# Decoder layer with rotary self-attention, cross-attention and routed expert MLP

A Trainium2 kernel in raw Bass, and a series of changes to it. Each change is traced through the code, then its result is given.

The kernel works through eight chunks of 512 tokens, two per iteration, and each iteration has four phases: self-attention for both chunks, then cross-attention for both. While one phase runs its four attention units, the engines prepare the projections of the next phase as a list of items that alternate between two PSUM banks. `p_mm` counts the items the tensor engine has written and `p_read` counts, per bank, the items read out; `place` turns an item into both counts. The scalar engine takes the exponentials and most copies, the vector engine the maxima, rotations, norms and residuals, and gpsimd the low halves of the fp16 split and the row sums. Afterwards the tokens are sorted by expert, run through the expert MLP in tiles, and added back into `x2`, with every cross-engine order set by explicit semaphore counts.

## The inputs

The reference program's inputs, by name, type and shape:

~~~text
x: float32 [64, 64, 128]
ctx_1024: float32 [64, 64, 128]
mask_BxSxS2_if1: int32 [64, 64, 64]
L0_attn_wq: float32 [128, 128]
L0_attn_bq: float32 [128]
L0_attn_wk: float32 [128, 128]
L0_attn_bk: float32 [128]
L0_attn_wv: float32 [128, 128]
L0_attn_bv: float32 [128]
L0_attn_wo: float32 [128, 128]
L0_attn_bo: float32 [128]
L0_xattn_qw: float32 [128, 128]
L0_xattn_qb: float32 [128]
L0_xattn_kw: float32 [128, 128]
L0_xattn_kb: float32 [128]
L0_xattn_vw: float32 [128, 128]
L0_xattn_vb: float32 [128]
L0_xattn_ow: float32 [128, 128]
L0_xattn_ob: float32 [128]
L0_ffn_centroids: float32 [8, 128]
L0_ffn_ln_g: float32 [8, 128]
L0_ffn_ln_b: float32 [8, 128]
L0_ffn_w1: float32 [8, 512, 128]
L0_ffn_b1: float32 [8, 512]
L0_ffn_w2: float32 [8, 128, 512]
L0_ffn_b2: float32 [8, 128]
~~~

## The kernel

This version passes the check below. Parts that the changes do not touch are left out, as marked.

~~~python
import concourse.bass as bass
from concourse import mybir
from contextlib import ExitStack
B, S, D, H = 64, 64, 128, 16
HD = D // H
E, F = 8, 512
P = 128
T = B * S
NT = T // P
CHUNK = 512
UNITS = CHUNK // P
SEQS = CHUNK // S
NCH = T // CHUNK
GROUPS = 4
GH = H // GROUPS
PAIRS = H // 2
STK = 96
FC = F // P
FT = 40
EPS = 1e-5
MASKED = -2.0 ** 40
SCALE = HD ** -0.5
WCOLS = F + F + FC + D
PH = 4
ITERS = NCH // 2
C_ID, C_TRI, C_COS, C_SIN = 0, 128, 256, 320
C_MASK = 384
C_RANK = 388
C_SEG = 396
C_IOTA = C_SEG + E * NT
C_END = C_IOTA + FT
(WQ, WQR, WK, WKR, WV, WO, XQ, XK, XV, XO) = range(10)
def decoder_layer(nc, x, ctx_in, mask_q, mask_k, wts, bias_cols, bv_cols, bo_rows, consts, centro, ln_g, ln_b,
                  w1t, w2t, b1c, b2, out):
    f32, f16, bf16, i32 = mybir.dt.float32, mybir.dt.float16, mybir.dt.bfloat16, mybir.dt.int32
    ALU, ACT, AX = mybir.AluOpType, mybir.ActivationFunctionType, mybir.AxisListType
    es = ExitStack()
    with es:
        def sb(name, shape, dt=f32):
            return es.enter_context(nc.sbuf_tensor(name, shape, dt))
        def sem(name):
            return es.enter_context(nc.semaphore(name))
        xs_dram = nc.dram_tensor("sorted_in", (FT * P, D), f32, kind="Internal").ap()
        ys_dram = nc.dram_tensor("sorted_out", (FT * P, D), f32, kind="Internal").ap()
# ... lines 45 to 96 left out
        def late_sb(i, *dims):
            size = 1
            for d in dims:
                size *= d
            got, late[i] = late[i][:, 0:size], late[i][:, size:]
            return got if len(dims) == 1 else got.rearrange("p (a b) -> p a b", a=dims[0])
# ... lines 103 to 135 left out
        bank = [es.enter_context(nc.psum_tensor(f"bank{i}", [P, 512], f32)) for i in range(8)]
# ... lines 137 to 145 left out
        xn_ok, xb_ok = sem("xn_ok"), sem("xb_ok")
        p_mm, p_read = sem("p_mm"), [sem("p_read0"), sem("p_read1")]
        rope_ok, hi_ok, lo_ok = sem("rope_ok"), sem("hi_ok"), sem("lo_ok")
        kbd_ok = sem("kbd_ok")
        a_mm, mx_ok, b_mm, exp_ok, pv_mm = sem("a_mm"), sem("mx_ok"), sem("b_mm"), sem("exp_ok"), sem("pv_mm")
        rden_ok, on_ok, ot_mm, ot_ok, wo_mm, res_ok = (sem("rden_ok"), sem("on_ok"), sem("ot_mm"), sem("ot_ok"),
                                                       sem("wo_mm"), sem("res_ok"))
        b1_mm, b1_ok = sem("b1_mm"), sem("b1_ok")
        mv3_own, mv3_ok, r_own, r_ok = sem("mv3_own"), sem("mv3_ok"), sem("r_own"), sem("r_ok")
        xl_ok = sem("xl_ok")
        xhat_ok, base_ok = sem("xhat_ok"), sem("base_ok")
        route, amax_ok, sig_ok, oh_ok, rank_mm, rank_ok, et_ok = (sem("route"), sem("amax_ok"), sem("sig_ok"), sem("oh_ok"),
                                                                  sem("rank_mm"), sem("rank_ok"), sem("et_ok"))
        zeroed, scattered, scaled = sem("zeroed"), sem("scattered"), sem("scaled")
        wb_in = [sem(f"wb_in{r}") for r in range(4)]
        xt_in = [sem(f"xt_in{r}") for r in range(4)]
        yt_out = [sem(f"yt_out{r}") for r in range(4)]
        xtT_mm, xtT_ok, h_mm, relu_act, relu_dve, y_mm, y_ok = (sem("xtT_mm"), sem("xtT_ok"), sem("h_mm"), sem("relu_act"),
                                                                sem("relu_dve"), sem("y_mm"), sem("y_ok"))
        yg_in = [sem(f"yg_in{c}") for c in range(NT // 4)]
        out_ok, out_done = sem("out_ok"), sem("out_done")
        B1_COL = H * (HD + 1)
        FU = 8
        wflat = wpack[:, :, :].rearrange("p e c -> p (e c)")
        START = 1
        EXP0, PV0 = 2, 4
        XT0, RELU0, Y0 = 2, 2, 4
        STEPS_SELF = [[[], []], [["T"], ["K", "Kr"]], [["Q", "Qr"], ["L", "SK0", "SK1", "SK2", "SK3"]],
                      [["A", "SQ0", "SQ1", "SQ2", "SQ3"], ["V0", "V1"]]]
        STEPS_CROSS = [[[], []], [["T", "C"], ["K"]], [["Q"], ["SK0", "SK1", "SK2", "SK3"]],
                       [["SQ0", "SQ1", "SQ2", "SQ3"], ["V0", "V1"]]]
        SELF_ITEMS = [n for step in STEPS_SELF for part in step for n in part]
        CROSS_ITEMS = [n for step in STEPS_CROSS for part in step for n in part]
        def items(k):
            return SELF_ITEMS if k % PH < 2 else CROSS_ITEMS
        def step_items(k, u, after):
            return (STEPS_SELF if k % PH < 2 else STEPS_CROSS)[u][after]
        BODY_USES = 2 * len(SELF_ITEMS) + 2 * len(CROSS_ITEMS)
        def finish_place(it, k, name):
            if isinstance(it, int) and it == ITERS - 1:
                return PH, {"L": "T", "A": "K"}[name] if k < PH else {"L": "Kr", "A": "Q"}[name]
            return k + 1, name
        def finished(it, k):
            return it * 2 + (k - 2)
        def place(k, item):
            return sum(len(items(j)) for j in range(k)) + items(k).index(item)
        def pbank(k, item):
            return place(k, item) % 2
        def written(it, k, item):
            return it * BODY_USES + (place(k, item) + 1)
        def earlier_read(it, k, item):
            return it * (BODY_USES // 2) + place(k, item) // 2
        def read_out(it, k, item):
            return it * (BODY_USES // 2) + (place(k, item) // 2 + 1)
        block = es.enter_context(nc.Block())
        @block.sync
        def _(sp):
            def load_x(row, k):
                sp.dma_start(xin[k % 2][:, :, :],
                             x[bass.ds(row, CHUNK), :].rearrange("(u p) d -> p u d", p=P)).then_inc(x_in[k % 2], 16)
            def load_ctx(row, k):
                sp.dma_start(cin[k % 2][:, :, :],
                             ctx_in[bass.ds(row, CHUNK), :].rearrange("(u p) d -> p u d", p=P)).then_inc(c_in[k % 2], 16)
            def load_masks(row, k):
                for side, m in enumerate((mask_q, mask_k)):
                    sp.dma_start(mraw[k % 2][:, side, :, :],
                                 m[bass.ds(row, CHUNK), :].rearrange("(u p) s -> p u s", p=P)).then_inc(m_in[k % 2], 16)
            sp.dma_start(cst[:, :], consts).then_inc(w_in, 16)
            load_x(0 * CHUNK, 0)
            sp.dma_start(w[:, :, :], wts.rearrange("n i o -> i n o")).then_inc(w_in, 16)
# ... lines 216 to 246 left out
            def load_tile(tile, r):
                row = sp.snap(tile * P)
                expert = sp.value_load(et[0:1, bass.ds(tile, 1)], min_val=0, max_val=E - 1)
                col = sp.snap(expert * WCOLS)
                sp.dma_start(xt[r][:, :], xs_dram[bass.ds(row, P), :]).then_inc(xt_in[r], 16)
                sp.dma_start(wb[r][:, :], wflat[:, bass.ds(col, WCOLS)]).then_inc(wb_in[r], 16)
            def store_and_load(i, last):
                for j in range(FU):
                    sp.wait_ge(y_ok, i * FU + (j + 1 + Y0))
                    sp.dma_start(ys_dram[bass.ts(i * FU + j, P), :], yt[j % 4][:, :]).then_inc(yt_out[j % 4], 16)
                    if not (last and j + 4 >= FU):
                        load_tile(i * FU + (j + 4), j % 4)
# ... lines 259 to 268 left out
        @block.tensor
        def _(pe):
            def item(it, k, name):
                if name in "LA":
                    if k > PH - 1:
                        (transpose_rows if name == "L" else affinity)(it, k - 1)
                    else:
                        pe.wait_ge(p_read[pbank(k, name)], earlier_read(it, k, name))
                        pe.sem_inc(p_read[pbank(k, name)], 1)
                        pe.wait_ge(p_mm, written(it, k, name) - 1)
                        pe.sem_inc(p_mm, 1)
                    return
                par, bk = k % 2, bankP[pbank(k, name)]
                if place(k, name) > 1 or k > 0:
                    pe.wait_ge(p_read[pbank(k, name)], earlier_read(it, k, name))
                self_attn = k % PH < 2
                src = xnT if self_attn else cxT
                if name == "T":
                    pe.wait_ge(xn_ok, it * PH + (k + 1))
                    for u in range(UNITS):
                        last = nc.tensor.transpose(bk[:, u * P:(u + 1) * P], xn[:, u, :], ident)
                elif name == "C":
                    pe.wait_ge(c_in[par], it * 16 + 16)
                    for u in range(UNITS):
                        last = nc.tensor.transpose(bk[:, u * P:(u + 1) * P], cin[par][:, u, :], ident)
                elif name[0] == "S":
                    part, g = "KQ".index(name[1]), int(name[2])
                    if g == 0:
                        pe.wait_ge(hi_ok, it * (PH * 2) + (k * 2 + part + 1))
                        pe.wait_ge(lo_ok, it * (PH * 2) + (k * 2 + part + 1))
                    for hl, halves in enumerate((phi[part], plo[part])):
                        last = nc.tensor.matmul(bk[0:STK, :], sel16[:, part, hl, g, :], halves[:, :], start=hl == 0, stop=hl == 1)
                elif name in ("V0", "V1"):
                    for j in range(4):
                        seq = 4 * int(name[1]) + j
                        last = nc.tensor.matmul(bk[:, j * D:(j + 1) * D], src[:, seq, :, :].rearrange("p a s -> p (a s)"),
                                                w[:, WV if self_attn else XV, :], start=True, stop=True)
                else:
                    if name == "K":
                        for n in ("T",) if self_attn else ("T", "C"):
                            pe.wait_ge(p_read[pbank(k, n)], read_out(it, k, n))
                    wi = {"Q": WQ, "Qr": WQR, "K": WK, "Kr": WKR}[name] if self_attn else {"Q": XQ, "K": XK}[name]
                    last = nc.tensor.matmul(bk[:, :].rearrange("p (b s) -> p b s", b=SEQS), w[:, wi, :], (xnT if name[0] == "Q" else src)[:, :, 0, :], start=True, stop=True)
                last.then_inc(p_mm, 1)
            UB = PH * UNITS
            def bank_for(it, k, name):
                kk, nm = finish_place(it, k, name)
                pe.wait_ge(p_read[pbank(kk, nm)], earlier_read(it, kk, nm))
                return bankP[pbank(kk, nm)]
            def transpose_rows(it, k):
                bk = bank_for(it, k, "L")
                pe.wait_ge(xl_ok, finished(it, k))
                for u in range(UNITS):
                    last = nc.tensor.transpose(bk[:, u * P:(u + 1) * P], xl[:, u, :], ident)
                last.then_inc(p_mm, 1)
            def affinity(it, k):
                bk = bank_for(it, k, "A")
                kl, nl = finish_place(it, k, "L")
                pe.wait_ge(p_read[pbank(kl, nl)], read_out(it, kl, nl))
                for u in range(UNITS):
                    last = nc.tensor.matmul(bk[:, u * E:(u + 1) * E], xlT[:, u, :], cT[:, :], start=True, stop=True)
                last.then_inc(p_mm, 1)
            def scores(it, k, u):
                par = k % 2
                if u == 0 and k % PH > 1:
                    pe.wait_ge(madd_ok, it * 2 + (k - 1))
                if u == 0:
                    pe.wait_ge(kbd_ok, it * (PH * GH) + (k + 1) * GH)
                    for name in ("SQ2", "SQ3"):
                        pe.wait_ge(p_read[pbank(k, name)], read_out(it, k, name))
                for h in range(2):
                    if k > 0 or u > 0:
                        pe.wait_ge(mx_ok, it * 2 * UB + (2 * (k * UNITS + u) - 1 + h))
                    cross = k % PH > 1
                    if cross:
                        nc.tensor.matmul(bankA[h][:, :], idb[:, :], madd[par][:, 0, u, :].unsqueeze(1).broadcast_to([P, 8, S]),
                                         start=True, stop=False, skip_group_check=True)
                    for gl in range(2):
                        g = 2 * h + gl
                        for b in range(2):
                            tok = slice(u * P + b * S, u * P + (b + 1) * S)
                            last = nc.tensor.matmul(
                                bankA[h][b * S:(b + 1) * S, gl * 256:(gl + 1) * 256], qs[par][:, g, tok],
                                kbd[par][:, g, 2 * u + b, :, :].rearrange("p s t -> p (s t)"), start=not cross, stop=True, skip_group_check=cross)
                    last.then_inc(a_mm, 1)
            def scores_t(it, k, u, b):
                par = k % 2
                if b == 0:
                    pe.wait_ge(mx_ok, it * 2 * UB + 2 * (k * UNITS + u + 1))
                pe.wait_ge(exp_ok, it * 2 * UB + (2 * (k * UNITS + u) + b - 1 + EXP0))
                tok = slice(u * P + b * S, u * P + (b + 1) * S)
                for pr in range(PAIRS):
# ... lines 361 to 368 left out
                if k % PH > 1:
                    last = nc.tensor.matmul(bankB[b][:, :], dupid[b][:, :, :].rearrange("p a s -> p (a s)"),
                                            madd[par][:, 1, u, :].unsqueeze(1).broadcast_to([P, PAIRS, S]),
                                            start=False, stop=True, skip_group_check=True)
                last.then_inc(b_mm, 1)
            def attend(it, k, u):
                par = k % 2
                if u == 0:
                    for name in ("V0", "V1"):
                        pe.wait_ge(p_read[pbank(k, name)], read_out(it, k, name))
                pe.wait_ge(on_ok, it * UB + (k * UNITS + u + START))
                for b in range(2):
                    pe.wait_ge(exp_ok, it * 2 * UB + (2 * (k * UNITS + u) + b + 1 + EXP0))
                    for pr in range(PAIRS):
                        last = nc.tensor.matmul(bankO[b * S:(b + 1) * S, pr * 18:(pr + 1) * 18],
                                                prob[(2 * u + b) % 4][:, pr * S:(pr + 1) * S],
                                                v9[par][:, 2 * u + b, pr, :, :].rearrange("p a d -> p (a d)"), start=True, stop=True)
                    last.then_inc(pv_mm, 1)
            def out_transpose(it, k, u):
                pe.wait_ge(on_ok, it * UB + (k * UNITS + u + 1 + START))
                pe.wait_ge(res_ok, it * UB + (k * UNITS + u + START))
                nc.tensor.transpose(bankY[:, 0:P], on[:, :, :].rearrange("p h d -> p (h d)"), ident).then_inc(ot_mm, 1)
            def out_project(it, k, u):
                pe.wait_ge(ot_ok, it * UB + (k * UNITS + u + 1))
                nc.tensor.matmul(bankY[:, P:2 * P], onT[:, :], w[:, WO if k % PH < 2 else XO, :],
                                 start=True, stop=True).then_inc(wo_mm, 1)
            pe.sem_inc(pv_mm, PV0)
            for s in (ot_mm, b_mm, h_mm):
# ... lines 397 to 415 left out
            def phase(it, k, last=False):
                for u in range(UNITS):
                    ahead = not last
                    scores_t(it, k, u, 0)
                    if k or u:
                        out_transpose(it, *((k, u - 1) if u else (k - 1, UNITS - 1)))
                    scores_t(it, k, u, 1)
                    if k or u:
                        out_project(it, *((k, u - 1) if u else (k - 1, UNITS - 1)))
                    if last and u == 3:
                        affinity(it, k)
                    for name in step_items(k + 1, u, 0) if ahead else ():
                        item(it, k + 1, name)
                    if ahead or u < UNITS - 1:
                        scores(it, k + (u + 1) // UNITS, (u + 1) % UNITS)
                    attend(it, k, u)
                    if last and u == 2:
                        transpose_rows(it, k)
                    for name in step_items(k + 1, u, 1) if ahead else ():
                        item(it, k + 1, name)
            phase(0, 0)
            with pe.Fori(0, ITERS - 1) as it:
                for k in range(1, PH + 1):
                    phase(it, k)
            for k in range(1, PH):
                phase(ITERS - 1, k, k == PH - 1)
            out_transpose(ITERS - 1, PH - 1, UNITS - 1)
            out_project(ITERS - 1, PH - 1, UNITS - 1)
# ... lines 444 to 447 left out
            nc.tensor.matmul(bankP[1][:, 0:E * NT], ones[:, :], oh[:, :, :].rearrange("p e t -> p (e t)"),
                             start=True, stop=True).then_inc(rank_mm, 1)
            pe.wait_ge(rank_ok, 1)
            def up_t(i, j):
                pe.wait_ge(xt_in[j % 4], i * (FU // 4 * 16) + (j // 4 + 1) * 16)
                pe.wait_ge(xtT_ok, i * FU + (j - 1 + XT0))
                nc.tensor.transpose(bankA[j % 2][:, 0:P], xt[j % 4][:, :], ident).then_inc(xtT_mm, 1)
            def up(i, j):
                pe.wait_ge(xtT_ok, i * FU + (j + 1 + XT0))
                pe.wait_ge(wb_in[j % 4], i * (FU // 4 * 16) + (j // 4 + 1) * 16)
                pe.wait_ge(relu_act, i * FU + (j - 1 + RELU0))
                pe.wait_ge(relu_dve, i * FU + (j - 1 + Y0))
                for c in range(FC):
                    dst = (bankB, bankP)[c // 2][j % 2]
                    last = nc.tensor.matmul(dst[:, (c % 2) * P:(c % 2 + 1) * P], wb[j % 4][:, c * P:(c + 1) * P], xtT[j % 2][:, :],
                                            start=True, stop=True)
                last.then_inc(h_mm, 1)
            def down(i, j):
                pe.wait_ge(relu_act, i * FU + (j + 1 + RELU0))
                pe.wait_ge(relu_dve, i * FU + (j + 1 + Y0))
                pe.wait_ge(y_ok, i * FU + (j - 1 + Y0))
                dst = (bankO, bankY)[j % 2]
                for c in range(FC):
                    last = nc.tensor.matmul(dst[:, 0:D], hT[j % 2][:, c, :], wb[j % 4][:, F + c * P:F + (c + 1) * P],
                                            start=(c == 0), stop=(c == FC - 1))
                last.then_inc(y_mm, 1)
# ... lines 474 to 483 left out
        def _(act):
            UB = PH * UNITS
# ... lines 486 to 490 left out
            def copy_rows(it, k, name, dst):
                act.wait_ge(p_mm, written(it, k, name))
                nc.scalar.activation(dst[:, :, :, :], bankP[pbank(k, name)][:, :].rearrange("p (b s) -> p b s", b=SEQS)
                                     .unsqueeze(2).broadcast_to([P, SEQS, 2, S]), ACT.Copy).then_inc(p_read[pbank(k, name)], 1)
# ... lines 495 to 506 left out
            def values(it, k, name):
                bk, j = bankP[pbank(k, name)], int(name[1])
                if k > 0:
                    act.wait_ge(pv_mm, it * 2 * UB + ((k - 1) * 2 * UNITS + PV0))
                act.wait_ge(p_mm, written(it, k, name))
                src = bk[:, :].rearrange("p (b r t d) -> p b r t d", b=4, r=PAIRS, t=2)
                for t in range(2):
                    half = slice(t * S, (t + 1) * S)
                    ins = nc.scalar.activation(v9[k % 2][half, 4 * j:4 * j + 4, :, t, 0:HD], src[half, :, :, t, :], ACT.Copy)
                ins.then_inc(p_read[pbank(k, name)], 1)
            def stack(it, k, name):
                bk, g = bankP[pbank(k, name)], int(name[2])
                act.wait_ge(p_mm, written(it, k, name))
                nc.scalar.activation((ks if name[1] == "K" else qs[k % 2])[:, g, :], bk[0:STK, :], ACT.Copy)\
                    .then_inc(p_read[pbank(k, name)], 1)
            def copy_rows_t(it, k):
                kk, nm = finish_place(it, k, "L")
                act.wait_ge(p_mm, written(it, kk, nm))
                nc.scalar.activation(xlT[:, :, :].rearrange("p a d -> p (a d)"), bankP[pbank(kk, nm)][:, :], ACT.Copy)\
                    .then_inc(p_read[pbank(kk, nm)], 1)
            def exps(it, k, u, b):
                act.wait_ge(b_mm, it * 2 * UB + (2 * (k * UNITS + u) + b + 1 + START))
                act.wait_ge(pv_mm, it * 2 * UB + (2 * (k * UNITS + u) + b - 3 + PV0))
                nc.scalar.activation(prob[(2 * u + b) % 4][:, :], bankB[b][:, :], ACT.Exp, scale=SCALE).then_inc(exp_ok, 1)
            def copy_out_t(it, k, u):
                act.wait_ge(ot_mm, it * UB + (k * UNITS + u + 1 + START))
                nc.scalar.activation(onT[:, :], bankY[:, 0:P], ACT.Copy).then_inc(ot_ok, 1)
            def prepare(it, k, names):
                for name in names:
                    if name == "T":
                        copy_rows(it, k, name, xnT)
                    elif name == "C":
                        copy_rows(it, k, name, cxT)
                    elif name in ("K", "Q"):
                        high(it, k, 0 if name == "K" else 1)
                    elif name[0] == "S":
                        stack(it, k, name)
                    elif name == "L" and k > PH - 1:
                        copy_rows_t(it, k - 1)
                    elif name in ("V0", "V1"):
                        values(it, k, name)
# ... lines 548 to 551 left out
            def expert_rows(it, k):
                for u in range(UNITS):
                    ins = nc.scalar.activation(
                        xhat[:, bass.ds(it * (2 * UNITS) + ((k - 3) * UNITS + u), 1), :].rearrange("p a d -> p (a d)"),
                        xl[:, u, :], ACT.Copy, scale=r2[:, u:u + 1])
                ins.then_inc(xhat_ok, 1)
            def phase(it, k, last=False):
                for u in range(UNITS):
                    ahead = not last
                    exps(it, k, u, 0)
                    if ahead and u == 2:
                        prepare(it, k + 1, ["K"])
                    if k or u:
                        copy_out_t(it, *((k, u - 1) if u else (k - 1, UNITS - 1)))
                    exps(it, k, u, 1)
                    if last and u == 2:
                        copy_rows_t(it, k)
                    if ahead:
                        prepare(it, k + 1, [n for after in range(2) for n in step_items(k + 1, u, after) if n != "K"])
                    if k > 2 and u == 3:
                        expert_rows(it, k)
            phase(0, 0)
            with act.Fori(0, ITERS - 1) as it:
                for k in range(1, PH + 1):
                    phase(it, k)
            for k in range(1, PH):
                phase(ITERS - 1, k, k == PH - 1)
            copy_out_t(ITERS - 1, PH - 1, UNITS - 1)
            copy_rows_t(ITERS - 1, PH)
            expert_rows(ITERS - 1, PH)
            act.wait_ge(amax_ok, 1)
            nc.scalar.activation(alpha[:, :], amax[:, :], ACT.Exp, scale=-1.0).then_inc(sig_ok, 1)
            with act.Fori(0, FT // FU) as i:
                for j in range(FU):
                    act.wait_ge(xtT_mm, i * FU + (j + 1))
                    act.wait_ge(h_mm, i * FU + (max(j - 1, 0) + START))
                    nc.scalar.activation(xtT[j % 2][:, :], bankA[j % 2][:, 0:P], ACT.Copy).then_inc(xtT_ok, 1)
                    act.wait_ge(h_mm, i * FU + (j + 1 + START))
                    act.wait_ge(y_mm, i * FU + (j - 1 + Y0))
                    for c in range(2):
                        ins = nc.scalar.activation(hT[j % 2][:, c, :], bankB[j % 2][:, c * P:(c + 1) * P], ACT.Relu,
                                                   bias=wb[j % 4][:, 2 * F + c:2 * F + c + 1])
                    ins.then_inc(relu_act, 1)
        @block.vector
        def _(dve):
            UB = PH * UNITS
# ... lines 598 to 602 left out
            for i in range(2):
                for t in range(2):
                    ins = nc.vector.memset(v9[i][t * S:(t + 1) * S, :, :, t, HD], 1.0)
            ins.then_inc(v9_ok, 1)
            nc.vector.memset(sel16[:, :, :, :, :], 0.0).then_inc(sel_zero, 1)
            nc.vector.memset(ones[:, :], 1.0).then_inc(setup_dve, 1)
            dve.wait_ge(w_in, 80)
            nc.vector.tensor_scalar(negid[:, :], ident, -1.0, None, ALU.mult).then_inc(setup_dve, 1)
            nc.vector.tensor_copy(idb[:, :], ident).then_inc(setup_dve, 1)
            for b in range(2):
# ... lines 613 to 621 left out
            def rows(k, u):
                return (xin if k % PH < 2 else x1)[k % 2][:, u, :]
            def row_stats(it, k, u):
                if k % PH < 2:
                    if u == 0:
                        dve.wait_ge(x_in[k % 2], it * 16 + (k // PH + 1) * 16)
                else:
                    dve.wait_ge(res_ok, it * UB + ((k - 2) * UNITS + u + 1 + START))
                ins = nc.vector.bn_stats(stats[:, u, :], rows(k, u))
                if u == UNITS - 1:
                    ins.then_inc(ln_own, 1)
            def moments(it, k):
                dve.wait_ge(ln_own, it * PH + (k + 1))
                nc.vector.memset(scratch[:, 0:1], 0.0).then_inc(spare, 1)
                for u in range(UNITS):
                    ins = nc.vector.bn_aggr(mv[:, u, :], stats[:, u, :])
                ins.then_inc(ln_stats, 1)
            def norm(it, k):
                if k > 0:
                    dve.wait_ge(p_mm, written(it, k - 1, "T"))
                dve.wait_ge(rstd_ok, it * PH + (k + 1))
                for u in range(UNITS):
                    ins = nc.vector.tensor_scalar(xn[:, u, :], rows(k, u), mv[:, u, 0:1], rstd[:, u:u + 1], ALU.subtract, ALU.mult)
                ins.then_inc(xn_ok, 1)
            def rotate(it, k, name):
                part = 0 if name[0] == "K" else 1
                if name in ("K", "Q") and k > 0:
                    dve.wait_ge(lo_ok, it * (PH * 2) + (2 * k - 1 + part))
                dve.wait_ge(p_mm, written(it, k, name))
                rot = len(name) > 1
                bi = {"Q": 0, "Qr": 1, "K": 2, "Kr": 3}[name]
                col = C_SIN if rot else C_COS
                nc.vector.scalar_tensor_tensor(
                    (t_sin if rot else p32)[part][:, :].rearrange("p (b s) -> p b s", b=SEQS),
                    bankP[pbank(k, name)][:, :].rearrange("p (b s) -> p b s", b=SEQS), bcol[:, bi:bi + 1],
                    cst[:, col:col + S].unsqueeze(1).broadcast_to([P, SEQS, S]), ALU.add, ALU.mult).then_inc(p_read[pbank(k, name)], 1)
            def mask_terms(it, k):
                dve.wait_ge(m_in[k % 2], it * 32 + 32)
                dve.wait_ge(b_mm, it * 2 * UB + ((k - 1) * 2 * UNITS + START))
                nc.vector.tensor_scalar(madd[k % 2][:, :, :, :], mraw[k % 2][:, :, :, :], 0.0, MASKED, ALU.is_equal, ALU.mult)\
                    .then_inc(madd_ok, 1)
            def mask_keys(it, k):
                for name in ("SK2", "SK3"):
                    dve.wait_ge(p_read[pbank(k, name)], read_out(it, k, name))
                if k > 0:
                    dve.wait_ge(b_mm, it * 2 * UB + ((k - 1) * 2 * UNITS + START))
                for s in range(GH):
                    nc.vector.tensor_scalar(kbd[k % 2][:, :, :, s, :], ks[:, :, :].rearrange("p g (b t) -> p g b t", b=SEQS), cst[0:STK, C_MASK + s:C_MASK + s + 1],
                                            None, ALU.mult).then_inc(kbd_ok, 1)
            def maxima(it, k, u):
                if k > 0 or u > 0:
                    dve.wait_ge(b_mm, it * 2 * UB + (2 * (k * UNITS + u) - 2 + START))
                for h in range(2):
                    dve.wait_ge(a_mm, it * 2 * UB + (2 * (k * UNITS + u) + h + 1))
                    nc.vector.tensor_reduce(mx[u % 2][:, 8 * h:8 * h + 8], bankA[h][:, :].rearrange("p (h t) -> p h t", t=S),
                                            AX.X, ALU.max).then_inc(mx_ok, 1)
            def normalise(it, k, u):
                dve.wait_ge(pv_mm, it * 2 * UB + (2 * (k * UNITS + u) + 2 + PV0))
                o9 = bankO[:, 0:H * 9].rearrange("p (h d) -> p h d", h=H)
                nc.vector.reciprocal(rden[:, :], o9[:, :, HD]).then_inc(rden_ok, 1)
                dve.wait_ge(rden_ok, it * UB + (k * UNITS + u + 1))
                dve.wait_ge(ot_mm, it * UB + (k * UNITS + u + START))
                nc.vector.tensor_tensor(on[:, :, :], o9[:, :, 0:HD], rden[:, :].unsqueeze(2).broadcast_to([P, H, HD]),
                                        ALU.mult).then_inc(on_ok, 1)
            def residual(it, k, u):
                dve.wait_ge(wo_mm, it * UB + (k * UNITS + u + 1))
                if u == 0:
                    dve.wait_ge(xb_ok, it * PH + (k + 1))
                if k % PH < 2:
                    dst = x1[k % 2][:, u, :]
                else:
                    dst = x2[:, bass.ds(it * (2 * UNITS) + ((k % 2) * UNITS + u), 1), :].rearrange("p a d -> p (a d)")
                nc.vector.tensor_tensor(dst, bankY[:, P:2 * P], xb[k % 2][:, u, :], ALU.add).then_inc(res_ok, 1)
            for u in range(UNITS):
                row_stats(0, 0, u)
            moments(0, 0)
            norm(0, 0)
            for name in ("K", "Kr", "Q", "Qr"):
                rotate(0, 0, name)
            mask_keys(0, 0)
            maxima(0, 0, 0)
            def out_stats(it, k, u):
                dve.wait_ge(res_ok, it * UB + (k * UNITS + u + 1 + START))
                nc.vector.memset(scratch[:, 1:2], 0.0).then_inc(spare, 1)
                ins = nc.vector.bn_stats(stat3[:, u, :], x2[:, bass.ds(it * (2 * UNITS) + ((k % 2) * UNITS + u), 1), :]
                                         .rearrange("p a d -> p (a d)"))
                if u == UNITS - 1:
                    ins.then_inc(mv3_own, 1)
            def out_moments(it, k):
                dve.wait_ge(mv3_own, finished(it, k))
                nc.vector.memset(scratch[:, 2:3], 0.0).then_inc(spare, 1)
                for u in range(UNITS):
                    ins = nc.vector.bn_aggr(mv3[:, u, :], stat3[:, u, :])
                ins.then_inc(mv3_ok, 1)
            def third_norm(it, k):
                dve.wait_ge(b1_mm, 1)
                dve.wait_ge(scaled, 1)
                dve.wait_ge(xhat_ok, finished(it, k) - 1 + START)
                dve.wait_ge(base_ok, finished(it, k) - 1 + START)
                dve.wait_ge(r_ok, finished(it, k))
                for u in range(UNITS):
                    ins = nc.vector.tensor_scalar(xl[:, u, :], x2[:, bass.ds(it * (2 * UNITS) + ((k - 3) * UNITS + u), 1), :]
                                                  .rearrange("p a d -> p (a d)"), mv3[:, u, 0:1], r1[:, u:u + 1],
                                                  ALU.subtract, ALU.mult)
                ins.then_inc(xl_ok, 1)
            def copy_affinity(it, k):
                kk, nm = finish_place(it, k, "A")
                dve.wait_ge(p_mm, written(it, kk, nm))
                nc.vector.tensor_copy(aff[:, bass.ds(it * (2 * UNITS) + (k - 3) * UNITS, UNITS), :],
                                      bankP[pbank(kk, nm)][:, 0:UNITS * E].rearrange("p (u e) -> p u e", e=E))\
                    .then_inc(p_read[pbank(kk, nm)], 1)
            def finish_unit(it, pk, pu):
                residual(it, pk, pu)
                if pk % PH < 2:
                    row_stats(it, pk + 2, pu)
                else:
                    out_stats(it, pk, pu)
            def phase(it, k, last=False):
                for u in range(UNITS):
                    ahead = not last
                    if k or u:
                        finish_unit(it, *((k, u - 1) if u else (k - 1, UNITS - 1)))
                    if k > 2 and u == 3:
                        copy_affinity(it, k)
                    if ahead:
                        if u == 0:
                            if (k + 1) % PH < 2:
                                for v in range(UNITS):
                                    row_stats(it, k + 1, v)
                            moments(it, k + 1)
                        if u == 1 and (k + 1) % PH > 1:
                            mask_terms(it, k + 1)
                        if u == 2 and (k + 1) % PH < 2:
                            rotate(it, k + 1, "Q")
                            rotate(it, k + 1, "Qr")
                        if u == UNITS - 1:
                            mask_keys(it, k + 1)
                    if k > 2 and u == 0:
                        out_moments(it, k)
                    if ahead or u < UNITS - 1:
                        maxima(it, k + (u + 1) // UNITS, (u + 1) % UNITS)
                    if k > 2 and u == 2:
                        third_norm(it, k)
                    normalise(it, k, u)
                    if ahead:
                        if u == 0:
                            norm(it, k + 1)
                        if u == 1 and (k + 1) % PH < 2:
                            rotate(it, k + 1, "K")
                            rotate(it, k + 1, "Kr")
            phase(0, 0)
            with dve.Fori(0, ITERS - 1) as it:
                for k in range(1, PH + 1):
                    phase(it, k)
            for k in range(1, PH):
                phase(ITERS - 1, k, k == PH - 1)
            finish_unit(ITERS - 1, PH - 1, UNITS - 1)
            out_moments(ITERS - 1, PH)
            third_norm(ITERS - 1, PH)
            copy_affinity(ITERS - 1, PH)
            step = [0]
            def chained(ins):
                step[0] += 1
                ins.then_inc(route, 1)
                dve.wait_ge(route, step[0])
            kk, nm = finish_place(ITERS - 1, PH, "A")
            dve.wait_ge(p_read[pbank(kk, nm)], read_out(ITERS - 1, kk, nm))
            nc.vector.tensor_reduce(amax[:, :], aff[:, :, :], AX.X, ALU.max).then_inc(amax_ok, 1)
            dve.wait_ge(amax_ok, 1)
# ... lines 791 to 794 left out
            nc.vector.tensor_tensor(oh[:, :, :], sel[:, :].unsqueeze(1).broadcast_to([P, E, NT]),
                                    cst[:, C_RANK:C_RANK + E].unsqueeze(2).broadcast_to([P, E, NT]), ALU.is_equal).then_inc(oh_ok, 1)
            dve.wait_ge(rank_mm, 1)
            nc.vector.tensor_copy(pre[:, :, :].rearrange("p e t -> p (e t)"), bankP[0][:, 0:E * NT])
# ... lines 799 to 826 left out
            def hidden(i, j):
                dve.wait_ge(h_mm, i * FU + (j + 1 + START))
                dve.wait_ge(y_mm, i * FU + (j - 1 + Y0))
                for c in range(2, FC):
                    ins = nc.vector.tensor_scalar(hT[j % 2][:, c, :], bankP[j % 2][:, (c - 2) * P:(c - 1) * P],
                                                  wb[j % 4][:, 2 * F + c:2 * F + c + 1], 0.0, ALU.add, ALU.max)
                ins.then_inc(relu_dve, 1)
            def result(i, j):
                dve.wait_ge(y_mm, i * FU + (j + 1 + Y0))
                dve.wait_ge(yt_out[j % 4], i * (FU // 4 * 16) + (j // 4 * 16 + START))
                nc.vector.tensor_tensor(yt[j % 4][:, :], (bankO, bankY)[j % 2][:, 0:D], wb[j % 4][:, 2 * F + FC:WCOLS],
                                        ALU.add).then_inc(y_ok, 1)
            with dve.Fori(0, FT // FU) as i:
                for j in range(FU):
                    hidden(i, j)
                    if j > 0:
                        result(i, j - 1)
                result(i, FU - 1)
            dve.wait_ge(base_ok, NCH + START)
            for t in range(NT):
                dve.wait_ge(yg_in[t // 4], 64)
                nc.vector.scalar_tensor_tensor(x2[:, t, :], xhat[:, t, :], alpha[:, t:t + 1], x2[:, t, :],
                                               ALU.mult, ALU.add).then_inc(out_ok, 1)
        @block.gpsimd
        def _(pool):
            UB = PH * UNITS
            pool.sem_inc(base_ok, START)
            nc.gpsimd.memset(minus_half[:, :], -0.5)
# ... lines 855 to 860 left out
            def rows(k):
                return (xin if k % PH < 2 else x1)[k % 2]
            def prepare_rows(it, k):
# ... lines 864 to 869 left out
                if k > 0:
                    pool.wait_ge(res_ok, it * UB + ((k - 1) * UNITS + START))
                nc.gpsimd.tensor_tensor(xb[k % 2][:, :, :], rows(k)[:, :, :],
                                        bo_eff[:, (k % PH) // 2, :].unsqueeze(1).broadcast_to([P, UNITS, D]),
                                        ALU.add).then_inc(xb_ok, 1)
            def low(it, k, part):
                name = "KQ"[part]
                if k % PH < 2:
                    pool.wait_ge(p_read[pbank(k, name + "r")], read_out(it, k, name + "r"))
                    if k > 0:
                        pool.wait_ge(lo_ok, it * (PH * 2) + (k * 2 - 1 + part))
                    nc.gpsimd.tensor_tensor(p32[part][:, :], p32[part][:, :], t_sin[part][:, :], ALU.add).then_inc(rope_ok, 1)
                    pool.wait_ge(hi_ok, it * (PH * 2) + (k * 2 + part + 1))
                else:
                    pool.wait_ge(p_read[pbank(k, name)], read_out(it, k, name))
                nc.gpsimd.tensor_tensor(plo[part][:, :], p32[part][:, :], phi[part][:, :], ALU.subtract).then_inc(lo_ok, 1)
            pool.wait_ge(bo_done, 1)
# ... lines 887 to 895 left out
                def chained(ins):
                    count[0] += 1
                    ins.then_inc(r_own, 1)
                    pool.wait_ge(r_own, it * 10 + count[0])
# ... lines 900 to 907 left out
            def add_rows(it, k):
                pool.wait_ge(xl_ok, finished(it, k))
                part = x2[:, bass.ds(it * (2 * UNITS) + (k - 3) * UNITS, UNITS), :]
                nc.gpsimd.tensor_tensor(part, part, xl[:, :, :], ALU.add).then_inc(base_ok, 1)
            def phase(it, k, last=False):
                if not last:
                    prepare_rows(it, k + 1)
                if k > 2:
                    deviations(it, k)
                if not last:
                    low(it, k + 1, 0)
                    low(it, k + 1, 1)
                if k > 2:
                    add_rows(it, k)
# ... lines 922 to 941 left out
def kernel(**inputs):
# ... lines 943 to 959 left out
    consts[:, C_COS:C_COS + S] = np.tile(np.cos(emb).T, (H, 1))
    consts[:, C_SIN:C_SIN + S] = np.tile((np.sin(emb) * sign).T, (H, 1))
# ... lines 962 to 977 left out
    for name, value in arrays.items():
        feed[f"in_{name}"] = np.ascontiguousarray(value)
        args.append(nc.dram_tensor(f"in_{name}", value.shape, mybir.dt.from_np(value.dtype), kind="ExternalInput").ap())
    out = nc.dram_tensor("out", (T, D), mybir.dt.float32, kind="ExternalOutput").ap()
# ... lines 982 to 985 left out
~~~

## The check

Each version is built for the chip and then run in the instruction-level simulator with its race detector on. The run must end, and the outputs must be finite and agree with the reference within bounds. A version can fail by a data race (a PSUM bank conflict among them), a semaphore race, a deadlock, NaN or inf, wrong values, a read of memory that it has not written, or a refusal by the build. The simulator fills memory that was never written with NaN and refuses most reads of bytes that still belong to an earlier tile.

## Change 1, to the kernel above

This one passes the check and is taken as given; some later changes start from it.

~~~diff
--- before.py
+++ after.py
@@ -332,8 +332,9 @@
                 par = k % 2
                 if u == 0 and k % PH > 1:
                     pe.wait_ge(madd_ok, it * 2 + (k - 1))
+                if u < 2:
+                    pe.wait_ge(kbd_ok, it * (PH * 2) + (2 * k + u + 1))
                 if u == 0:
-                    pe.wait_ge(kbd_ok, it * (PH * GH) + (k + 1) * GH)
                     for name in ("SQ2", "SQ3"):
                         pe.wait_ge(p_read[pbank(k, name)], read_out(it, k, name))
                 for h in range(2):
@@ -660,14 +661,18 @@
                 dve.wait_ge(b_mm, it * 2 * UB + ((k - 1) * 2 * UNITS + START))
                 nc.vector.tensor_scalar(madd[k % 2][:, :, :, :], mraw[k % 2][:, :, :, :], 0.0, MASKED, ALU.is_equal, ALU.mult)\
                     .then_inc(madd_ok, 1)
-            def mask_keys(it, k):
-                for name in ("SK2", "SK3"):
-                    dve.wait_ge(p_read[pbank(k, name)], read_out(it, k, name))
-                if k > 0:
-                    dve.wait_ge(b_mm, it * 2 * UB + ((k - 1) * 2 * UNITS + START))
+            def mask_keys(it, k, rest):
+                if not rest:
+                    for name in ("SK2", "SK3"):
+                        dve.wait_ge(p_read[pbank(k, name)], read_out(it, k, name))
+                    if k > 0:
+                        dve.wait_ge(b_mm, it * 2 * UB + ((k - 1) * 2 * UNITS + START))
+                seqs = slice(2, SEQS) if rest else slice(0, 2)
                 for s in range(GH):
-                    nc.vector.tensor_scalar(kbd[k % 2][:, :, :, s, :], ks[:, :, :].rearrange("p g (b t) -> p g b t", b=SEQS), cst[0:STK, C_MASK + s:C_MASK + s + 1],
-                                            None, ALU.mult).then_inc(kbd_ok, 1)
+                    ins = nc.vector.tensor_scalar(kbd[k % 2][:, :, seqs, s, :],
+                                                  ks[:, :, :].rearrange("p g (b t) -> p g b t", b=SEQS)[:, :, seqs, :],
+                                                  cst[0:STK, C_MASK + s:C_MASK + s + 1], None, ALU.mult)
+                ins.then_inc(kbd_ok, 1)
             def maxima(it, k, u):
                 if k > 0 or u > 0:
                     dve.wait_ge(b_mm, it * 2 * UB + (2 * (k * UNITS + u) - 2 + START))
@@ -698,7 +703,8 @@
             norm(0, 0)
             for name in ("K", "Kr", "Q", "Qr"):
                 rotate(0, 0, name)
-            mask_keys(0, 0)
+            mask_keys(0, 0, False)
+            mask_keys(0, 0, True)
             maxima(0, 0, 0)
             def out_stats(it, k, u):
                 dve.wait_ge(res_ok, it * UB + (k * UNITS + u + 1 + START))
@@ -730,52 +736,58 @@
                 nc.vector.tensor_copy(aff[:, bass.ds(it * (2 * UNITS) + (k - 3) * UNITS, UNITS), :],
                                       bankP[pbank(kk, nm)][:, 0:UNITS * E].rearrange("p (u e) -> p u e", e=E))\
                     .then_inc(p_read[pbank(kk, nm)], 1)
-            def finish_unit(it, pk, pu):
-                residual(it, pk, pu)
+            def stats_unit(it, pk, pu):
                 if pk % PH < 2:
                     row_stats(it, pk + 2, pu)
                 else:
                     out_stats(it, pk, pu)
-            def phase(it, k, last=False):
+            def phase(it, k, last=False, more=True):
                 for u in range(UNITS):
                     ahead = not last
+                    pk, pu = (k, u - 1) if u else (k - 1, UNITS - 1)
                     if k or u:
-                        finish_unit(it, *((k, u - 1) if u else (k - 1, UNITS - 1)))
+                        residual(it, pk, pu)
                     if k > 2 and u == 3:
                         copy_affinity(it, k)
-                    if ahead:
-                        if u == 0:
-                            if (k + 1) % PH < 2:
-                                for v in range(UNITS):
-                                    row_stats(it, k + 1, v)
-                            moments(it, k + 1)
-                        if u == 1 and (k + 1) % PH > 1:
-                            mask_terms(it, k + 1)
-                        if u == 2 and (k + 1) % PH < 2:
-                            rotate(it, k + 1, "Q")
-                            rotate(it, k + 1, "Qr")
-                        if u == UNITS - 1:
-                            mask_keys(it, k + 1)
+                    if ahead and u == 2 and (k + 1) % PH < 2:
+                        rotate(it, k + 1, "Q")
+                        rotate(it, k + 1, "Qr")
+                    if ahead and u == UNITS - 1:
+                        mask_keys(it, k + 1, False)
+                    if ahead or u < UNITS - 1:
+                        maxima(it, k + (u + 1) // UNITS, (u + 1) % UNITS)
+                    if k or u:
+                        stats_unit(it, pk, pu)
+                    if ahead and u == 0:
+                        moments(it, k + 1)
+                    normalise(it, k, u)
                     if k > 2 and u == 0:
                         out_moments(it, k)
-                    if ahead or u < UNITS - 1:
-                        maxima(it, k + (u + 1) // UNITS, (u + 1) % UNITS)
                     if k > 2 and u == 2:
                         third_norm(it, k)
-                    normalise(it, k, u)
                     if ahead:
                         if u == 0:
                             norm(it, k + 1)
                         if u == 1 and (k + 1) % PH < 2:
                             rotate(it, k + 1, "K")
                             rotate(it, k + 1, "Kr")
+                        if u == 1 and (k + 1) % PH > 1:
+                            mask_terms(it, k + 1)
+                        if u == 2 and (k + 2) % PH < 2 and more:
+                            for v in range(UNITS):
+                                row_stats(it, k + 2, v)
+                        if u == UNITS - 1:
+                            mask_keys(it, k + 1, True)
+            for u in range(UNITS):
+                row_stats(0, 1, u)
             phase(0, 0)
             with dve.Fori(0, ITERS - 1) as it:
                 for k in range(1, PH + 1):
                     phase(it, k)
             for k in range(1, PH):
-                phase(ITERS - 1, k, k == PH - 1)
-            finish_unit(ITERS - 1, PH - 1, UNITS - 1)
+                phase(ITERS - 1, k, k == PH - 1, False)
+            residual(ITERS - 1, PH - 1, UNITS - 1)
+            stats_unit(ITERS - 1, PH - 1, UNITS - 1)
             out_moments(ITERS - 1, PH)
             third_norm(ITERS - 1, PH)
             copy_affinity(ITERS - 1, PH)
~~~

## Change 2, to the kernel above

~~~diff
--- before.py
+++ after.py
@@ -567,9 +567,11 @@
                     if last and u == 2:
                         copy_rows_t(it, k)
                     if ahead:
-                        prepare(it, k + 1, [n for after in range(2) for n in step_items(k + 1, u, after) if n != "K"])
+                        prepare(it, k + 1, [n for n in step_items(k + 1, u, 0) if n != "K"])
                     if k > 2 and u == 3:
                         expert_rows(it, k)
+                    if ahead:
+                        prepare(it, k + 1, [n for n in step_items(k + 1, u, 1) if n != "K"])
             phase(0, 0)
             with act.Fori(0, ITERS - 1) as it:
                 for k in range(1, PH + 1):
~~~

The change splits the scalar engine's `prepare` call in two and places `expert_rows` between the items before and after `attend`. Two things are to be checked: whether `xl` and `r2` are already ordered before `expert_rows` by waits that precede its new position, and whether the `values` copies, now later in the stream, still release `p_read` without a circular wait.

At u = 2 of phases 3 and 4, `step_items(k + 1, 2, 1)` begins with "L", so `copy_rows_t` waits for the `p_mm` count of that transpose. The tensor engine issues it behind `pe.wait_ge(xl_ok, finished(it, k))`, and `third_norm` raises `xl_ok` only after its wait on `r_ok`. `expert_rows` runs at u = 3. It moves ahead of "V0" and "V1" alone, and those wait on `pv_mm` and `p_mm` counts that `xl` and `r2` do not need. The chain through "L" is therefore already in front of the new position.

At u = 3 the scalar engine visits "A", "SQ0" to "SQ3", then `expert_rows`, then "V0" and "V1", so the items keep their order. `expert_rows` holds four activations and no wait. `values` still needs only attends of earlier phases and its own matmul, and no tensor-engine wait in the printed code uses `xhat_ok`. `third_norm` waits for `xhat_ok` of the previous chunk, which now comes sooner. The two copies are delayed by finite work, and `p_read` is still released.

Verdict: it passes the check.

Result: the version passed the check.

## Change 3, on top of change 1

~~~diff
--- before.py
+++ after.py
@@ -568,9 +568,11 @@
                     if last and u == 2:
                         copy_rows_t(it, k)
                     if ahead:
-                        prepare(it, k + 1, [n for after in range(2) for n in step_items(k + 1, u, after) if n != "K"])
+                        prepare(it, k + 1, [n for n in step_items(k + 1, u, 0) if n != "K"])
                     if k > 2 and u == 3:
                         expert_rows(it, k)
+                    if ahead:
+                        prepare(it, k + 1, [n for n in step_items(k + 1, u, 1) if n != "K"])
             phase(0, 0)
             with act.Fori(0, ITERS - 1) as it:
                 for k in range(1, PH + 1):
@@ -741,7 +743,7 @@
                     row_stats(it, pk + 2, pu)
                 else:
                     out_stats(it, pk, pu)
-            def phase(it, k, last=False, more=True):
+            def phase(it, k, last=False):
                 for u in range(UNITS):
                     ahead = not last
                     pk, pu = (k, u - 1) if u else (k - 1, UNITS - 1)
@@ -773,7 +775,7 @@
                             rotate(it, k + 1, "Kr")
                         if u == 1 and (k + 1) % PH > 1:
                             mask_terms(it, k + 1)
-                        if u == 2 and (k + 2) % PH < 2 and more:
+                        if u == 2 and (k + 2) % PH < 2:
                             for v in range(UNITS):
                                 row_stats(it, k + 2, v)
                         if u == UNITS - 1:
@@ -785,7 +787,7 @@
                 for k in range(1, PH + 1):
                     phase(it, k)
             for k in range(1, PH):
-                phase(ITERS - 1, k, k == PH - 1, False)
+                phase(ITERS - 1, k, k == PH - 1)
             residual(ITERS - 1, PH - 1, UNITS - 1)
             stats_unit(ITERS - 1, PH - 1, UNITS - 1)
             out_moments(ITERS - 1, PH)
~~~

The change moves `expert_rows` between two `prepare` calls and removes the `more` flag that limited the early `row_stats` calls in the closing phases. Two things are to be checked: whether `xl` and `r2` are ready when `expert_rows` runs at its new place, and whether every `x_in` count awaited by `row_stats` in the closing phases is reached by the loads issued.

"L" is reached by `prepare` at u = 2 of phases 3 and 4, where `copy_rows_t` waits for a transpose issued after `xl_ok`. `third_norm` raises `xl_ok` behind its own `r_ok` wait. `expert_rows` runs at u = 3, behind that copy, so `xl` and `r2` are ready.

`row_stats` waits for `it * 16 + (k // PH + 1) * 16` on `x_in[k % 2]`. The input has T = 4096 rows, so NCH = 8 chunks alternate between two buffers and each counter ends at 4 · 16 = 64. The loop asks at most 32 + 32 = 64, in `row_stats(2, 4, 0)`. Closing phase 2 now meets `(k + 2) % PH < 2` at u = 2 and calls `row_stats(3, 4, 0)`, which asks for 48 + 32 = 80. There is no ninth chunk.

The vector engine stops there, ahead of `mask_keys(3, 3, False)` at u = 3. Fifteen phases have raised `kbd_ok` to 30, while `scores(3, 3, 0)` waits for 24 + 6 + 1 = 31. The tensor engine stops before `attend` and "V0", the scalar engine waits for "V0", and nothing can raise `x_in[0]`.

Verdict: it deadlocks.

Result: the version deadlocked.

~~~text
DeadlockException: Deadlock detected!
simulate(): machine quiescent with 17 timeline(s) still parked — deadlock:
  core 0 I-155: parked on SemWait { wait: SyncWait { sync_type: semaphore, id: 159, ant_name: Some("scattered"), wait_mode: sem_ge_imm, wait_value: Some(512), wait_reg: None }, receive_overhead_ns: 0 }
  core 0 I-3788: parked on SemWait { wait: SyncWait { sync_type: semaphore, id: 130, ant_name: Some("kbd_ok"), wait_mode: sem_ge_imm, wait_value: Some(31), wait_reg: None }, receive_overhead_ns: 12 }
  core 0 I-5184: parked on SemWait { wait: SyncWait { sync_type: semaphore, id: 124, ant_name: Some("p_mm"), wait_mode: sem_ge_imm, wait_value: Some(247), wait_reg: None }, receive_overhead_ns: 8 }
[cut]
~~~

## Change 4, to the kernel above

~~~diff
--- before.py
+++ after.py
@@ -275,7 +275,6 @@
                     else:
                         pe.wait_ge(p_read[pbank(k, name)], earlier_read(it, k, name))
                         pe.sem_inc(p_read[pbank(k, name)], 1)
-                        pe.wait_ge(p_mm, written(it, k, name) - 1)
                         pe.sem_inc(p_mm, 1)
                     return
                 par, bk = k % 2, bankP[pbank(k, name)]
@@ -842,7 +841,6 @@
                     if j > 0:
                         result(i, j - 1)
                 result(i, FU - 1)
-            dve.wait_ge(base_ok, NCH + START)
             for t in range(NT):
                 dve.wait_ge(yg_in[t // 4], 64)
                 nc.vector.scalar_tensor_tensor(x2[:, t, :], xhat[:, t, :], alpha[:, t:t + 1], x2[:, t, :],
~~~

The change removes the tensor engine's `p_mm` wait before a placeholder `sem_inc`, and the vector engine's `base_ok` wait before the final output loop. Two things are to be checked: whether each awaited `p_mm` count is reached only after the matmuls it stands for have completed, and whether the final loop's accesses to `x2` are ordered after the writes of `add_rows`.

In phase 0 the items begin with "T", "K", "Kr", "Q", "Qr", "L", so "Qr" stands for `p_mm` count 5 and the placeholder "L" for 6. The count for "Qr" rides on its matmul; the count for "L" is a bare `pe.sem_inc(p_mm, 1)`. The Trainium skill's page on PSUM says that an increment run by the sequencer waits only until earlier instructions are dispatched. The remaining wait before it is `p_read[1]` at `earlier_read` = 2, which the reads of "K" and "Q" satisfy.

So "Q" is rotated, the placeholder fires while the "Qr" matmul is still in flight, and `p_mm` goes from 4 to 5. `rotate(0, 0, "Qr")` waits for 5 and may read `bankP[0]` before its result is there. Two updates can meet that one wait.

The final loop may be a second fault. `third_norm(ITERS - 1, PH)` waits for `base_ok` at 8, and the eighth `add_rows`, on `x2` tiles 28 to 31, makes it 9; no printed wait covers it. The `p_mm` fault belongs to the first chunk and is met first.

Verdict: it fails with a semaphore race.

Result: the version failed with a semaphore race.

~~~text
SemaphoreRace: PE (I-642) increments semaphore 124:p_mm from 5 to 6 and is not ordered after DVE (I-5365)'s wait for it >= 5, which can be met by PE (I-639) (incremented it to 5) and also by this update: on hardware the wait may pass after either.
~~~

## Change 5, on top of change 1

~~~diff
--- before.py
+++ after.py
@@ -170,10 +170,10 @@
         START = 1
         EXP0, PV0 = 2, 4
         XT0, RELU0, Y0 = 2, 2, 4
-        STEPS_SELF = [[[], []], [["T"], ["K", "Kr"]], [["Q", "Qr"], ["L", "SK0", "SK1", "SK2", "SK3"]],
-                      [["A", "SQ0", "SQ1", "SQ2", "SQ3"], ["V0", "V1"]]]
-        STEPS_CROSS = [[[], []], [["T", "C"], ["K"]], [["Q"], ["SK0", "SK1", "SK2", "SK3"]],
-                       [["SQ0", "SQ1", "SQ2", "SQ3"], ["V0", "V1"]]]
+        STEPS_SELF = [[[], [], []], [[], ["T"], ["K", "Kr"]], [["Q", "Qr"], [], ["SK0", "SK1", "SK2", "SK3"]],
+                      [["L", "SQ0", "SQ1", "SQ2", "SQ3"], [], ["A", "V0", "V1"]]]
+        STEPS_CROSS = [[[], [], []], [[], ["T", "C"], ["K"]], [["Q"], [], ["SK0", "SK1", "SK2", "SK3"]],
+                       [["SQ0", "SQ1", "SQ2", "SQ3"], [], ["V0", "V1"]]]
         SELF_ITEMS = [n for step in STEPS_SELF for part in step for n in part]
         CROSS_ITEMS = [n for step in STEPS_CROSS for part in step for n in part]
         def items(k):
@@ -424,15 +424,17 @@
                     if k or u:
                         out_project(it, *((k, u - 1) if u else (k - 1, UNITS - 1)))
                     if last and u == 3:
-                        affinity(it, k)
+                        transpose_rows(it, k)
                     for name in step_items(k + 1, u, 0) if ahead else ():
                         item(it, k + 1, name)
                     if ahead or u < UNITS - 1:
                         scores(it, k + (u + 1) // UNITS, (u + 1) % UNITS)
+                    for name in step_items(k + 1, u, 1) if ahead else ():
+                        item(it, k + 1, name)
                     attend(it, k, u)
-                    if last and u == 2:
-                        transpose_rows(it, k)
-                    for name in step_items(k + 1, u, 1) if ahead else ():
+                    if last and u == 3:
+                        affinity(it, k)
+                    for name in step_items(k + 1, u, 2) if ahead else ():
                         item(it, k + 1, name)
             phase(0, 0)
             with pe.Fori(0, ITERS - 1) as it:
@@ -565,12 +567,14 @@
                     if k or u:
                         copy_out_t(it, *((k, u - 1) if u else (k - 1, UNITS - 1)))
                     exps(it, k, u, 1)
-                    if last and u == 2:
+                    if last and u == 3:
                         copy_rows_t(it, k)
                     if ahead:
-                        prepare(it, k + 1, [n for after in range(2) for n in step_items(k + 1, u, after) if n != "K"])
+                        prepare(it, k + 1, step_items(k + 1, u, 0) + step_items(k + 1, u, 1))
                     if k > 2 and u == 3:
                         expert_rows(it, k)
+                    if ahead:
+                        prepare(it, k + 1, [n for n in step_items(k + 1, u, 2) if n != "K"])
             phase(0, 0)
             with act.Fori(0, ITERS - 1) as it:
                 for k in range(1, PH + 1):
@@ -747,8 +751,6 @@
                     pk, pu = (k, u - 1) if u else (k - 1, UNITS - 1)
                     if k or u:
                         residual(it, pk, pu)
-                    if k > 2 and u == 3:
-                        copy_affinity(it, k)
                     if ahead and u == 2 and (k + 1) % PH < 2:
                         rotate(it, k + 1, "Q")
                         rotate(it, k + 1, "Qr")
@@ -765,6 +767,8 @@
                         out_moments(it, k)
                     if k > 2 and u == 2:
                         third_norm(it, k)
+                    if k > 2 and u == 3:
+                        copy_affinity(it, k)
                     if ahead:
                         if u == 0:
                             norm(it, k + 1)
~~~

The change gives each step list three parts, issues "T" and "C" between `scores` and `attend`, and moves "L" into the last unit and "A" behind that unit's `attend`, with `copy_rows_t` and `copy_affinity` moved to match. Two things are to be checked: whether every engine visits the items in an order consistent with `place`, and whether `copy_affinity` after `normalise` frees its bank without a circular wait among `p_read`, `p_mm` and `pv_mm`.

`SELF_ITEMS` flattens to "T", "K", "Kr", "Q", "Qr", "SK0" to "SK3", "L", "SQ0" to "SQ3", "A", "V0", "V1". The tensor engine issues parts 0, 1 and 2 around `scores` and `attend`, unit by unit, which is that order. The scalar engine takes "T" at u = 1, "K", "Q" and "SK" at u = 2, then "L", "SQ" and "V". The vector engine rotates "K", "Kr", then "Q", "Qr", and reads "A" last. In the last phase `finish_place` gives "L" and "A" places 62 and 63, and `transpose_rows` precedes `affinity`. All orders agree with `place`.

For k + 1 = 4, "A" has place 76 and "V1" place 78, both bank 0. The tensor engine issues `attend`, "A", "V0", "V1". `normalise` needs the `pv_mm` of that `attend` and an `ot_mm` count from an `out_transpose` issued before it; `copy_affinity` then needs "A". "A" needs the reads of "SQ2", place 74, and of "L", which the scalar engine makes before "V0". `copy_affinity` then frees "V1". For k + 1 = 5 the places are 93 and 95 in bank 1, with the same waits. No wait points backwards.

Verdict: it passes the check.

Result: the version passed the check.
